# A change to a kernel

A Trainium2 kernel in Tile for eight cores. Each change is traced through the code before it is run; then its result is given, and at the end why.

## The inputs

From the reference program:

~~~python
kernel_name = 'mk_decoder_postln_d1_seqx_r4_422b66'
~~~

The reference program's inputs, by name, type and shape, before any split over the cores:

~~~text
x: bfloat16 [16, 128, 1024]
ctx_4096: bfloat16 [16, 128, 1024]
L0_attn_W_in: bfloat16 [4096, 1024]
L0_attn_conv_w: bfloat16 [2048, 4]
L0_attn_conv_b: bfloat16 [2048]
L0_attn_W_x: bfloat16 [96, 2048]
L0_attn_W_dt: bfloat16 [2048, 64]
L0_attn_b_dt: bfloat16 [2048]
L0_attn_A_log: bfloat16 [2048, 16]
L0_attn_D: bfloat16 [2048]
L0_attn_W_out: bfloat16 [1024, 2048]
L0_xattn_Wq: bfloat16 [512, 128]
L0_xattn_Wk: bfloat16 [512, 128]
L0_xattn_Wv: bfloat16 [512, 128]
L0_xattn_Wo: bfloat16 [128, 512]
L0_xattn_bo: bfloat16 [128]
L0_xattn_g: bfloat16 [1, 128, 1]
L0_ffn_router_w: bfloat16 [4, 1024]
L0_ffn_A: bfloat16 [4, 16, 1024]
L0_ffn_B: bfloat16 [4, 1024, 16]
~~~

## The kernel

This version passes the check below. Parts that the changes do not touch are left out, as marked.

~~~python
import contextlib
import math
import concourse.bass as bass
import concourse.tile as tile
from concourse import mybir
from concourse.masks import make_identity
from concourse.kernels.custom_comms.mesh import tile_mesh_allgather_device
BF = mybir.dt.bfloat16
F32 = mybir.dt.float32
ACT = mybir.ActivationFunctionType
ALU = mybir.AluOpType
AX = mybir.AxisListType
P = 128
H = 1024
DIN = 2048
KT = 16
N = 16
R = 64
NB = 2
HB = 8
def input_shard_spec():
    r = ("core_a", "core_b", "hbm")
    return {"x": (r, None, None), "ctx_4096": (r, None, None)}
def kernel(tc, ins, outs):
# ... lines 25 to 29 left out
    ):
        def st(shape, dt, name, tag=None, bufs=1):
            return cp.tile(shape, dt, name=name, tag=tag or name, bufs=bufs)
        def ps(tag, name, dt=F32, bufs=2):
            w = 512 if dt == F32 else 1024
            return pp.tile([P, w], dt, name=name, tag=tag, bufs=bufs)
        TAGS = {"pb": 2, "y": 1, "f": 1, "wo": 4}
# ... lines 37 to 40 left out
        def rps(which, name, dt=F32):
            lst, k = rot[which]
            rot[which][1] += 1
            t = lst[k % len(lst)]
            return ps(t, name, dt, TAGS[t])
        E = mybir.EngineType
# ... lines 47 to 50 left out
        WqT = st([P, 1, 512], BF, "WqT")
        WoT = st([P, 4, P], BF, "WoT")
        ctxTt = st([P, NB, HB, P], BF, "ctxTt")
        ctxT = [ctxTt[:, b] for b in range(NB)]
        wxT = st([P, KT, 96], BF, "wxT")
        ctx = st([P, NB, H], BF, "ctx")
        wv = st([P, 4, P], BF, "wv")
        smallw = st([16, 6 * P], BF, "smallw")
        alog = st([16, P, N], BF, "alog", "dB")
        wdt = st([P, KT, R], BF, "wdt")
        wdtT = st([R + 1, DIN], BF, "wdtT")
# ... lines 62 to 95 left out
        ident = st([P, P], BF, "ident")
# ... lines 97 to 109 left out
        hsel = st([P, 4, 8], BF, "hsel")
# ... lines 111 to 114 left out
        hselT = st([8, 512], BF, "hselT")
        nhselT = st([8, 512], BF, "nhselT")
# ... lines 117 to 120 left out
        NA = 2
# ... lines 122 to 127 left out
        kq = [(b, k, hf) for b in range(NB) for k in range(4) for hf in range(2)]
        def kmax():
            if kq:
                b, k, hf = kq.pop(0)
                pk = rps("pro", "kps")
                pe.matmul(pk[:], WkT[:, 0, k * P:(k + 1) * P], ctx[:, b, hf * 512:(hf + 1) * 512], start=True, stop=True)
                dve.tensor_reduce(mx2[:, b, k, hf:hf + 1], pk[:], AX.X, ALU.max)
        for _ in range(3):
            kmax()
        cvec = st([P, 6, KT], F32, "cvec")
        pt = rps("pro", "cvps", BF)
        for j in range(4):
            pe.transpose(pt[:, j * KT:(j + 1) * KT], smallw[:, 0:512].rearrange("k (p j) -> k j p", j=4)[:, j, :], ident[0:16, 0:16])
        for j in range(2):
            pe.transpose(pt[:, (4 + j) * KT:(5 + j) * KT], smallw[:, 512 + j * P:512 + (j + 1) * P], ident[0:16, 0:16])
        dve.tensor_copy(cvec[:].rearrange("p a b -> p (a b)"), pt[:, 0:6 * KT])
        for _ in range(3):
            kmax()
        nA = st([P, KT, N], F32, "nA")
        pt = rps("pro", "alps", BF)
        for n in range(N):
            pe.transpose(pt[:, n * KT:(n + 1) * KT], alog[:, :, n], ident[0:16, 0:16])
        act.activation(nA[:].rearrange("p k n -> p n k"), pt[:, 0:N * KT].rearrange("p (n k) -> p n k", n=N), ACT.Exp)
        act.preload_act_table_set("silu_and_others")
        for _ in range(2):
            kmax()
        u = st([P, KT, NB, P], BF, "u")
        cvd_t = st([P, 2, 2, 4, P], BF, "cvd_t", "gh")
        acc_t = st([P, 2, 2, NB, P], F32, "acc_t", "Cb")
        pssm = ps("y", "pssm", F32, 1)
        Dd = st([P, KT, P], BF, "Dd")
        convd = {}
        for s_ in range(1, 8, 2):
            if s_ == 5:
                pool.tensor_scalar(nA[:], nA[:], -1.0, None, ALU.mult)
            convd[s_] = cvd_t[:, (s_ // 2) % 2]
        def build_convd(s_):
            for j in range(2):
                for jj in range(4):
                    pool.tensor_scalar(convd[s_][:, j, jj, :], ident[:], cvec[:, jj, 2 * s_ + j:2 * s_ + j + 1], None, ALU.mult)
        build_convd(1)
        build_convd(3)
        def ssm_mm(kt):
            for b in range(NB):
                pe.matmul(pssm[:, b * 96:(b + 1) * 96], u[:, kt, b, :], wxT[:, kt, :], start=(kt == 0 and b == 0), stop=(kt == KT - 1), skip_group_check=True)
        def in_proj(s_):
            pi = rps("pro", "inps")
            for j in range(2):
                kt = 2 * s_ + j
                for hb in range(HB):
                    pe.matmul(pi[:, j * 256:(j + 1) * 256], win[kt // 4][:, hb, (kt % 4) * P:(kt % 4 + 1) * P], xT[:, hb, :], start=(hb == 0), stop=(hb == HB - 1))
            act.activation(xpads[s_ % 3][:, :, :, 3:], pi[:].rearrange("p (k b t) -> p k b t", k=2, b=NB), ACT.Copy)
        def conv(s_):
            xpad = xpads[s_ % 3]
            if s_ % 2:
                pc = rps("pro", "cvps2")
                for j in range(2):
                    for jj in range(4):
                        pe.matmul(pc[:, j * 256:(j + 1) * 256], convd[s_][:, j, jj, :], xpad[:, j, :, jj:jj + P], start=(jj == 0), stop=(jj == 3))
                srcs = [pc[:, j * 256:(j + 1) * 256].rearrange("p (b t) -> p b t", b=NB) for j in range(2)]
                if s_ + 4 < 8:
                    build_convd(s_ + 4)
            else:
                acc = acc_t[:, (s_ // 2) % 2]
                for j in range(2):
                    kt = 2 * s_ + j
                    dve.tensor_scalar(acc[:, j], xpad[:, j, :, 0:P], cvec[:, 0, kt:kt + 1], None, ALU.mult)
                    for jj in range(1, 4):
                        dve.scalar_tensor_tensor(acc[:, j], xpad[:, j, :, jj:jj + P], cvec[:, jj, kt:kt + 1], acc[:, j], ALU.mult, ALU.add)
                srcs = [acc[:, j] for j in range(2)]
            for j in range(2):
                kt = 2 * s_ + j
                act.activation(u[:, kt, :, :], srcs[j], ACT.Silu, bias=cvec[:, 4, kt:kt + 1])
        def wdt_tr(g4):
            pt = rps("pro", "wdtps", BF)
            for j in range(8):
                pe.transpose(pt[0:R, j * P:(j + 1) * P], wdt[:, g4 * 8 + j, :], ident[:])
            dve.tensor_copy(wdtT[0:R, g4 * 1024:(g4 + 1) * 1024], pt[0:R, :])
        for s_ in range(8):
            in_proj(s_)
            if s_ >= 1:
                conv(s_ - 1)
            kmax()
            if s_ >= 3:
                ssm_mm(2 * s_ - 6)
                ssm_mm(2 * s_ - 5)
        ssm_mm(10)
        ssm_mm(11)
        conv(7)
        act.preload_act_table_set("softplus")
        wdt_tr(0)
        ssm_mm(12)
        ssm_mm(13)
        wdt_tr(1)
        ssm_mm(14)
        ssm_mm(15)
        for kt in range(KT):
            pool.tensor_scalar(Dd[:, kt, :], ident[:], cvec[:, 5, kt:kt + 1], None, ALU.mult)
        ssm = st([P, NB, 96], F32, "ssm")
        dve.tensor_copy(ssm[:].rearrange("p b c -> p (b c)"), pssm[:, 0:192])
        sq = st([P, NB, 96], F32, "sq")
        dve.tensor_tensor(sq[:], ssm[:], ssm[:], ALU.mult)
        ssq = st([P, 3, NB], F32, "ssq")
        rms = st([P, 3, NB], F32, "rms")
        dve.tensor_reduce(ssq[:, 0, :], sq[:, :, 0:R], AX.X, ALU.add)
        dve.tensor_scalar(ssq[:, 0, :], ssq[:, 0, :], 1.0 / R, 1e-6, ALU.mult, ALU.add)
        pool.tensor_tensor(rms[:, 0, :], ssq[:, 0, :], c_mh[:, 0:2], ALU.pow)
        dve.tensor_reduce(ssq[:, 1:3, :].rearrange("p a b -> p b a"), sq[:, :, R:96].rearrange("p b (a n) -> p b a n", a=2), AX.X, ALU.add)
        dve.tensor_scalar(ssq[:, 1:3, :], ssq[:, 1:3, :], 1.0 / N, 1e-6, ALU.mult, ALU.add)
        pool.tensor_tensor(rms[:, 1:3, :].rearrange("p a b -> p (a b)"), ssq[:, 1:3, :].rearrange("p a b -> p (a b)"), c_mh[:, 0:4], ALU.pow)
        tsn = st([P, NB, R], BF, "tsn")
        Bf = st([P, NB, N], F32, "Bf")
        Cf = st([P, NB, N], BF, "Cf")
        for b in range(NB):
            dve.tensor_scalar(tsn[:, b, :], ssm[:, b, 0:R], rms[:, 0, b:b + 1], None, ALU.mult)
        pt = rps("pro", "tsps", BF)
        for b in range(NB):
            pe.transpose(pt[0:R, b * P:(b + 1) * P], tsn[:, b, :], ident[:])
        dve.tensor_copy(tsT[0:R, :, :].rearrange("p b t -> p (b t)"), pt[0:R, 0:256])
        for b in range(NB):
            dve.tensor_scalar(Cf[:, b, :], ssm[:, b, R + N:96], rms[:, 2, b:b + 1], None, ALU.mult)
        for b in range(NB):
            dve.tensor_scalar(Bf[:, b, :], ssm[:, b, R:R + N], rms[:, 1, b:b + 1], None, ALU.mult)
# ... lines 251 to 253 left out
        Cb = st([P, NB, N, P], BF, "Cb")
        dB = st([P, NB, N, P], BF, "dB")
        CT = st([32, P], BF, "CT")
        def dt_part(k2):
            pd = rps("pro", "dtps")
            for j in range(2):
                kt = 2 * k2 + j
                pe.matmul(pd[:, j * 256:(j + 1) * 256], wdtT[:, kt * P:(kt + 1) * P], tsT[:].rearrange("p b t -> p (b t)"), start=True, stop=True)
            act.activation(dt[:, 2 * k2:2 * k2 + 2, :, :].rearrange("p k b t -> p (k b t)"), pd[:], ACT.Softplus)
        def dtu_mul(k2, eng):
            eng.tensor_tensor(dtu[k2][:], dt[:, 2 * k2:2 * k2 + 2, :, :], u[:, 2 * k2:2 * k2 + 2, :, :], ALU.mult)
        def dtu_tr(k2, eng, which="fill"):
            pt = rps(which, "dtuTps", BF)
            for b in range(NB):
                for j in range(2):
                    pe.transpose(pt[:, (b * 2 + j) * P:(b * 2 + j + 1) * P], dtu[k2][:, j, b, :], ident[:])
            dtuT[k2] = st([P, NB, 256], BF, f"dtuT{k2}", "dtuT", 3)
            o, i = dtuT[k2][:], pt[:, 0:512].rearrange("p (b d) -> p b d", b=2)
            if eng is act:
                act.activation(o, i, ACT.Copy)
            else:
                eng.tensor_copy(o, i)
        def build_dB(b, q):
            for n in range(4 * q, 4 * q + 4):
                dve.tensor_scalar(dB[:, b, n, :], ident[:], Bf[:, b, n:n + 1], None, ALU.mult)
        def build_Cb(b, q, eng):
            pc = rps("fill", "cbps")
            for n in range(4):
                pe.matmul(pc[:, n * P:(n + 1) * P], onehot[:, b * N + 4 * q + n, :], CT[:], start=True, stop=True)
            o = Cb[:, b, 4 * q:4 * q + 4, :].rearrange("p n t -> p (n t)")
            if eng is act:
                act.activation(o, pc[:], ACT.Copy)
            else:
                eng.tensor_copy(o, pc[:])
        def do_a(kt, n):
            act.activation(a_buf[kt % NA][:, :, n, 1:P], dt[:, kt, :, 1:P], ACT.Exp, scale=nA[:, kt, n:n + 1])
        dt_part(0)
        pt = rps("pro", "CTps", BF)
        pe.transpose(pt[0:32, 0:P], Cf[:].rearrange("p b n -> p (b n)"), ident[:])
        build_dB(0, 0)
        dve.tensor_copy(CT[:], pt[0:32, 0:P])
        dtu_mul(0, dve)
        build_dB(0, 1)
        for k2 in range(1, 8):
            dt_part(k2)
            if k2 == 1:
                dtu_tr(0, dve)
            if k2 <= 3:
                dtu_mul(k2, pool)
        build_dB(1, 0)
        act.preload_act_table_set("exp_and_others")
        for n in range(4):
            do_a(0, n)
        build_Cb(0, 0, dve)
        build_Cb(0, 1, act)
        for n in range(4, 8):
            do_a(0, n)
        build_dB(1, 1)
        build_Cb(1, 0, dve)
        early = {
            0: [lambda: build_Cb(1, 1, act)],
            1: [lambda: build_dB(0, 2), lambda: build_Cb(0, 2, act)],
            2: [lambda: build_dB(0, 3), lambda: build_Cb(0, 3, act)],
            3: [lambda: build_dB(1, 2), lambda: build_Cb(1, 2, act), lambda: dtu_mul(4, dve)],
            4: [lambda: build_dB(1, 3), lambda: build_Cb(1, 3, act), lambda: dtu_mul(5, dve)],
            5: [lambda: dtu_mul(6, dve)],
            6: [lambda: dtu_mul(7, dve)],
        }
        gth = {}
        gh = st([P, KT, NB, P], BF, "gh")
        MT = [st([P, 4, P], BF, f"MT{b}") for b in range(NB)]
        W2 = st([P, 8, P], BF, "W2")
        rAT = st([P, HB, 68], BF, "rAT")
        BTt = st([P, H], BF, "BT", "wxT")
        BT = BTt[0:R, :]
# ... lines 329 to 338 left out
        for i in range(2):
            tr(out=woutT[i][:], in_=ins["L0_attn_W_out"][i * 512:(i + 1) * 512, :])
        def gate(k2):
            box = []
            def part(z):
                j, hh = z // 2, z % 2
                if z == 0:
                    box.append(rps("fill", "gtps"))
                pi = box[0]
                kt = 2 * k2 + j
                for hb in range(hh * 4, hh * 4 + 4):
                    pe.matmul(pi[:, j * 256:(j + 1) * 256], wing[kt // 4][:, hb, (kt % 4) * P:(kt % 4 + 1) * P], xT[:, hb, :], start=(hb == 0), stop=(hb == HB - 1))
                if z == 3:
                    act.activation(gh[:, 2 * k2:2 * k2 + 2, :, :].rearrange("p k b t -> p (k b t)"), pi[:], ACT.Copy, scale=0.5)
            return [lambda z=z: part(z) for z in range(4)]
        def gtanh(k2):
            gth[k2] = st([P, 512], BF, f"gth{k2}", "gth", 2)
            act.activation(gth[k2][:], gh[:, 2 * k2:2 * k2 + 2, :, :].rearrange("p k b t -> p (k b t)"), ACT.Tanh)
        def f_w2(o2_):
            pw = rps("fill", "w2ps")
            for k in range(4):
                pe.matmul(pw[:, k * P:(k + 1) * P], wv[o2_ * 64:o2_ * 64 + 64, k, :], WoT[o2_ * 64:o2_ * 64 + 64, k, :], start=True, stop=True)
            act.activation(W2[:].rearrange("p (k o) c -> p o k c", o=2)[:, o2_], pw[:].rearrange("p (k c) -> p k c", k=4), ACT.Copy)
        def f_misc():
            dve.tensor_scalar(gsc[:], gg[:], math.sqrt(128.0), None, ALU.mult)
            dve.tensor_tensor(bog[:], bo[:], gsc[:], ALU.mult)
            dve.tensor_copy(bof[:], bo[:])
            pt = rps("fill", "hselps", BF)
            for k in range(4):
                pe.transpose(pt[0:8, k * P:(k + 1) * P], hsel[:, k, :], ident[:])
            act.activation(hselT[:], pt[0:8, 0:512], ACT.Copy)
            act.activation(nhselT[:], pt[0:8, 0:512], ACT.Copy, scale=-1.0)
        def f_rA():
            pt = rps("fill", "rAps", BF)
            for hb in range(HB):
                pe.transpose(pt[:, hb * 68:(hb + 1) * 68], rA[0:68, hb * P:(hb + 1) * P], ident[0:68, 0:68])
            act.activation(rAT[:].rearrange("p a b -> p (a b)"), pt[:, 0:HB * 68], ACT.Copy)
        def f_BT():
            pt = rps("fill", "BTps", BF)
            for hb in range(HB):
                pe.transpose(pt[0:R, hb * P:(hb + 1) * P], Bn[:, hb, :, :].rearrange("p e r -> p (e r)"), ident[:])
            act.activation(BT, pt[0:R, :], ACT.Copy, scale=4.0)
        def ctx_items(b):
            mxb = st([P, 4], BF, f"mxb{b}")
            nmx = st([1, 512], BF, f"nmx{b}", "nmx", 1)
            kh = st([P, HB, 512], BF, f"kh{b}", "kh")
            G = st([P, 512], BF, f"G{b}", "G", 1)
            rks = st([P, 4], F32, f"rks{b}")
            def f0():
                dve.tensor_tensor(mxb[:], mx2[:, b, :, 0], mx2[:, b, :, 1], ALU.max)
                pt = rps("fill", "mxps", BF)
                for k in range(4):
                    pe.transpose(pt[0:1, k * P:(k + 1) * P], mxb[:, k:k + 1], ident[:])
                act.activation(nmx[:], pt[0:1, 0:512], ACT.Copy, scale=-1.0)
            def f1(t8):
                pk = rps("fill", "khps")
                pe.matmul(pk[:], ctx[:, b, t8 * P:(t8 + 1) * P], WkT[:, 0, :], start=True, stop=False)
                pe.matmul(pk[:], ones[0:1, :], nmx[:], start=False, stop=True)
                act.activation(kh[:, t8, :], pk[:], ACT.Exp)
            box = []
            def f2(hh):
                if hh == 0:
                    box.append(rps("fill", "gps"))
                for t8 in range(hh * 4, hh * 4 + 4):
                    pe.matmul(box[0][:], ctxT[b][:, t8, :], kh[:, t8, :], start=(t8 == 0), stop=(t8 == 7))
                if hh == 1:
                    act.activation(G[:], box[0][:], ACT.Copy)
            def f3():
                pks = rps("fill", "ksps")
                for k in range(4):
                    for t8 in range(8):
                        pe.matmul(pks[:, k:k + 1], kh[:, t8, k * P:(k + 1) * P], ones[:, 0:1], start=(t8 == 0), stop=(t8 == 7))
                dve.reciprocal(rks[:], pks[:, 0:4])
                dve.tensor_scalar(rks[:], rks[:], 64 ** -0.5, None, ALU.mult)
            def f4():
                pm = rps("fill", "mps")
                for h in range(8):
                    k, o = h // 2, (h % 2) * 64
                    pe.matmul(pm[o:o + 64, k * P:(k + 1) * P], G[:, h * 64:(h + 1) * 64], W2[:, h, :], start=True, stop=True)
                for k in range(4):
                    act.activation(MT[b][:, k, :], pm[:, k * P:(k + 1) * P], ACT.Copy, scale=rks[:, k:k + 1])
            return [f0] + [(lambda t8=t8: f1(t8)) for t8 in range(8)] + [lambda: f2(0), lambda: f2(1), f3, f4]
        ev = []
        for k2 in range(1, 8):
            ev.append((16 * k2 - 9 - (k2 > 4) * 4 * (k2 - 4), lambda k2=k2: dtu_tr(k2, act, "fill" if k2 < 5 else "f")))
        for k2 in range(8):
            for z, f in enumerate(gate(k2)):
                ev.append((3 + 7.5 * k2 + 1.8 * z, f))
            ev.append((16 * k2 + 10, lambda k2=k2: gtanh(k2)))
        misc = [lambda: f_w2(0), lambda: f_w2(1), f_misc] + ctx_items(0) + ctx_items(1) + [f_rA, f_BT]
        for i_, f in enumerate(misc):
            ev.append((7.5 + 1.8 * i_, f))
        ev.sort(key=lambda z: z[0])
        WO0 = 68
        yg = gh
        NU = KT * 8
        LAG = 5
        def unit(i):
            kt, w = i // 8, i % 8
            p, z = w // 2, w % 2
            hf, b = (p // 2, p % 2) if kt < KT - 1 else (p % 2, p // 2)
            return kt, hf, b, 2 * hf + z
        pbt, hct, wo = {}, {}, []
        ybank = ps("y", "ybank", F32, 1)
        xtok = st([P, NB, H], BF, "xtok", "ctx")
        def do_b(i):
            kt, hf, b, q = unit(i)
            pbt[i] = ps("pb", "pbps", F32, 2)
            pe.matmul(pbt[i][:], dtuT[kt // 2][:, b, (kt % 2) * P:(kt % 2 + 1) * P], dB[:, b, 4 * q:4 * q + 4, :], start=True, stop=True)
        hbox = []
        def do_scan(i):
            kt, hf, b, q = unit(i)
            if i % 2 == 0:
                hbox.append(st([P, 1024], BF, "h", "h", 3))
            h = hbox[-1]
            z = i % 2
# ... lines 455 to 464 left out
        def ycols(kt, b):
            return (kt % 2) * 256 + b * P
        def do_nsum(i):
            kt, hf, b, q = unit(i)
            if i % 8 == 0:
                c = ycols(kt, 0)
                pe.matmul(ybank[:, c:c + 256], Dd[:, kt, :], u[:, kt, :, :], start=True, stop=False, skip_group_check=True)
            hc = hct.pop(i)
            c = ycols(kt, b)
            for n in range(4):
                pe.matmul(ybank[:, c:c + P], ident[:], hc[:, n * P:(n + 1) * P], start=False, stop=(q == 3 and n == 3), skip_group_check=True)
        def do_gate(kt, b0, nb, eng):
            t2 = st([P, 256], BF, "t2", "t2", 2)
            c = ycols(kt, b0)
            g0 = (kt % 2) * 256 + b0 * P
            dve.scalar_tensor_tensor(t2[:, 0:nb * P], gth[kt // 2][:, g0:g0 + nb * P], 1.0, ybank[:, c:c + nb * P], ALU.add, ALU.mult)
            eng.tensor_tensor(yg[:, kt, b0:b0 + nb, :].rearrange("p b t -> p (b t)"), t2[:, 0:nb * P], gh[:, kt, b0:b0 + nb, :].rearrange("p b t -> p (b t)"), ALU.mult)
        def wo_start():
            for b in range(NB):
                for hf in range(2):
                    t = ps("wo", f"wops{b}{hf}", F32, 4)
                    pe.matmul(t[:], ident[:], xtok[:, b, hf * 512:(hf + 1) * 512], start=True, stop=False)
                    wo.append(t)
        def wo_mm(kt, z):
            b, hf = z // 2, z % 2
            pe.matmul(wo[z][:], yg[:, kt, b, :], woutT[hf][:, kt, :], start=False, stop=(kt == KT - 1))
        wk = 0
        do_b(0)
        for i in range(NU):
# ... lines 494 to 496 left out
            do_scan(i)
            for f in early.pop(i, []):
                f()
            if kt == 0 and w < 2:
                for n in range(8 + 4 * w, 12 + 4 * w):
                    do_a(0, n)
            if kt + 1 < KT:
                do_a(kt + 1, 2 * w)
                do_a(kt + 1, 2 * w + 1)
            if i - LAG >= 0:
                do_nsum(i - LAG)
            while ev and i >= ev[0][0]:
                ev.pop(0)[1]()
            if i == WO0 - 2:
                sp.dma_start(out=xtok[:], in_=x_in[:, :, :].rearrange("b t h -> t b h"))
            if w == LAG and kt >= 1:
                do_gate(kt - 1, 0, NB, pool)
            if i == WO0:
                wo_start()
            elif i > WO0:
                for _ in range(2 if i > NU - 8 else 1):
                    if wk // 4 <= (i - LAG - 2) // 8 - 1 and wk < 4 * (KT - 1):
                        wo_mm(wk // 4, wk % 4)
                        wk += 1
        while ev:
            ev.pop(0)[1]()
        act.preload_act_table_set("natural_log_exp_and_others")
        L_ = KT - 1
        for i in range(NU - LAG, NU - 4):
            do_nsum(i)
        do_gate(L_, 0, 1, dve)
        while wk < 4 * (KT - 1):
            wo_mm(wk // 4, wk % 4)
            wk += 1
        wo_mm(L_, 0)
        wo_mm(L_, 1)
        for i in range(NU - 4, NU):
            do_nsum(i)
        do_gate(L_, 1, 1, dve)
        wo_mm(L_, 2)
        wo_mm(L_, 3)
        HF = [slice(0, 512), slice(512, 1024)]
        x12 = st([P, 4, H], BF, "x12", "dB")
        x1 = [x12[:, b, :] for b in range(NB)]
        x2 = [x12[:, 2 + b, :] for b in range(NB)]
        et = st([P, 2, 4, 512], BF, "et", "Cb")
        et2 = st([P, 2, 4, 512], BF, "et2", "u")
        t8k = st([P, 4, H], BF, "t8k", "dt")
        o2t = st([P, 4, 2, 512], BF, "o2t", "kh")
        rst = st([P, 2, 512], BF, "rst", "W2")
        lst = st([P, 2, 512], F32, "lst", "ctxTt")
        rnt = st([P, 4, 512], F32, "rnt", "abuf0")
        mt2 = st([P, NB, H], BF, "mt2", "wdtT")
        def ln_stats(st6, src, hf):
            dve.bn_stats(st6[:, hf, :], src)
        def ln_scale(st6, b, tag):
            mv = st([P, 2], F32, f"mv{tag}{b}")
            dve.bn_aggr(mv[:], st6[:].rearrange("p a b -> p (a b)"))
            lv = st([P, 3], F32, f"lv{tag}{b}")
            act.activation(lv[:, 0:1], mv[:, 1:2], ACT.Ln, bias=c_eps[:, 0:1])
            act.activation(lv[:, 1:2], lv[:, 0:1], ACT.Exp, scale=-0.5)
            dve.tensor_scalar(lv[:, 2:3], mv[:, 0:1], lv[:, 1:2], -1.0, ALU.mult, ALU.mult)
            return mv, lv
        def ln_apply(lv, out_ap, src, eng, mv):
            if eng is act:
                act.activation(out_ap, src, ACT.Identity, bias=lv[:, 2:3], scale=lv[:, 1:2])
            else:
                dve.tensor_scalar(out_ap, src, mv[:, 0:1], lv[:, 1:2], ALU.subtract, ALU.mult)
        r2 = {}
        st6b = [st([P, 2, 6], F32, f"st6b{b}") for b in range(NB)]
        def ln1(b):
            st6 = st([P, 2, 6], F32, f"st6a{b}")
            for hf in range(2):
                ln_stats(st6, wo[b * 2 + hf][:], hf)
            mv, lv = ln_scale(st6, b, "a")
            yield
            for hf in range(2):
                ln_apply(lv, x1[b][:, HF[hf]], wo[b * 2 + hf][:], act if hf == 0 else dve, mv)
            yield
        def half(b, hf):
            sl = HF[hf]
            e = (et if b == 0 else et2)[:, hf]
            o2, sq2 = o2t[:, b * 2 + hf, 0, :], o2t[:, b * 2 + hf, 1, :]
            rn = rnt[:, b * 2 + hf, :]
            rs = rst[0:8, hf, :]
            ls = lst[0:8, hf, :]
            m = mt2[0:8, b, sl]
            nmax = st([P, 4, 8], BF, f"nmax{b}{hf}")
            for t4 in range(4):
                t8 = hf * 4 + t4
                pq = rps("any", "qps")
                pe.matmul(pq[:], x1[b][:, t8 * P:(t8 + 1) * P], WqT[:, 0, :], start=True, stop=True)
                dve.tensor_reduce(nmax[:, t4, :], pq[:].rearrange("p (h d) -> p h d", h=8), AX.X, ALU.max)
            yield
            pt = rps("any", "mxT", BF)
            for t4 in range(4):
                pe.transpose(pt[0:8, t4 * P:(t4 + 1) * P], nmax[:, t4, :], ident[:])
            act.activation(m, pt[0:8, 0:512], ACT.Copy)
            yield
            for k in range(4):
                pq = rps("any", "q2ps")
                pe.matmul(pq[:], WqT[:, 0, k * P:(k + 1) * P], x1[b][:, sl], start=True, stop=False)
                pe.matmul(pq[:], nhselT[:, k * P:(k + 1) * P], m, start=False, stop=True)
                act.activation(e[:, k, :], pq[:], ACT.Exp)
            yield
            psm = rps("any", "smps")
            for k in range(4):
                pe.matmul(psm[0:8, :], hsel[:, k, :], e[:, k, :], start=(k == 0), stop=(k == 3))
            act.activation(ls, psm[0:8, :], ACT.Ln)
            act.activation(rs, ls, ACT.Exp, scale=-1.0)
            yield
            for k in range(4):
                pr = rps("any", "rbps")
                pe.matmul(pr[:], hselT[:, k * P:(k + 1) * P], rs, start=True, stop=True)
                dve.tensor_tensor(e[:, k, :], pr[:], e[:, k, :], ALU.mult)
            yield
            po = rps("any", "o2ps")
            for k in range(4):
                pe.matmul(po[:], MT[b][:, k, :], e[:, k, :], start=(k == 0), stop=(k == 3))
            act.activation(sq2, po[:], ACT.Square, bias=bof[:])
            act.activation(o2, po[:], ACT.Identity, bias=bog[:], scale=gsc[:])
            yield
            pn = rps("any", "nps")
            pe.matmul(pn[:], ones[:], sq2, start=True, stop=True)
            act.activation(rn, pn[:], ACT.Ln)
            act.activation(rn, rn, ACT.Exp, scale=-0.5)
            dve.scalar_tensor_tensor(o2, rn, 1e12, o2, ALU.min, ALU.mult)
            yield
            pr = rps("any", "r2ps")
            pe.matmul(pr[:], ident[:], x1[b][:, sl], start=True, stop=False)
            pe.matmul(pr[:], ident[:], o2, start=False, stop=True)
            ln_stats(st6b[b], pr[:], hf)
            r2[b, hf] = pr
            yield
        def post(b):
            mv, lv = ln_scale(st6b[b], b, "b")
            yield
            for hf in range(2):
                ln_apply(lv, x2[b][:, HF[hf]], r2[b, hf][:], act if hf == 0 else dve, mv)
            pt = rps("any", "x2T", BF)
            for hb in range(HB):
                pe.transpose(pt[:, hb * P:(hb + 1) * P], x2[b][:, hb * P:(hb + 1) * P], ident[:])
            x2T = t8k[:, b, :].rearrange("p (a c) -> p a c", a=HB)
            act.activation(t8k[:, b, 0:512], pt[:, 0:512], ACT.Copy)
            dve.tensor_copy(t8k[:, b, 512:1024], pt[:, 512:1024])
            yield
            pl = rps("any", "lmps")
            for hb in range(HB):
                pe.matmul(pl[:, 0:68], x2T[:, hb, :], rAT[:, hb, :], start=(hb == 0), stop=(hb == HB - 1))
            lm = st([P, 68], F32, f"lm{b}")
            dve.tensor_copy(lm[:], pl[:, 0:68])
            lg = lm[:, 64:68]
            nm = st([P, 4], F32, f"nm{b}")
            dve.tensor_reduce(nm[:, 0:1], lg, AX.X, ALU.max, negate=True)
            ex = st([P, 4], F32, f"ex{b}")
            act.activation(ex[:], lg, ACT.Exp, bias=nm[:, 0:1])
            l_j = lg.unsqueeze(1).to_broadcast([P, 4, 4])
            l_e = lg.unsqueeze(2).to_broadcast([P, 4, 4])
            gt = st([P, 4, 4], F32, f"gt{b}")
            eq = st([P, 4, 4], F32, f"eq{b}")
            dve.tensor_tensor(eq[:], l_j, l_e, ALU.is_equal)
            dve.tensor_tensor(gt[:], l_j, l_e, ALU.is_gt)
            dve.tensor_tensor(eq[:], eq[:], trilt[:], ALU.mult)
            dve.tensor_tensor(gt[:], gt[:], eq[:], ALU.add)
            rk = st([P, 4], F32, f"rk{b}")
            dve.tensor_reduce(rk[:], gt[:], AX.X, ALU.add)
            gv = st([P, 4], F32, f"gv{b}")
            dve.scalar_tensor_tensor(gv[:], rk[:], 1.5, ex[:], ALU.is_lt, ALU.mult)
            yield
            dve.tensor_reduce(nm[:, 1:2], gv[:], AX.X, ALU.add)
            dve.reciprocal(nm[:, 2:3], nm[:, 1:2])
            gm = st([P, 4, 16], BF, f"gm{b}")
            dve.scalar_tensor_tensor(gm[:], lm[:, 0:64].rearrange("p (e r) -> p e r", e=4), nm[:, 2:3], gv[:].unsqueeze(2).to_broadcast([P, 4, 16]), ALU.mult, ALU.mult)
            yield
            pt = rps("any", "gmT", BF)
            pe.transpose(pt[0:R, 0:P], gm[:].rearrange("p e r -> p (e r)"), ident[:])
            gmT = st([R, P], BF, f"gmT{b}")
            dve.tensor_copy(gmT[:], pt[0:R, 0:P])
            yield
            st6 = st([P, 2, 6], F32, f"st6c{b}")
            r3 = []
            for hf in range(2):
                pd = rps("any", "dlps")
                pe.matmul(pd[:], ident[:], x2[b][:, HF[hf]], start=True, stop=False)
                pe.matmul(pd[:], gmT[:], BT[:, HF[hf]], start=False, stop=True)
                ln_stats(st6, pd[:], hf)
                r3.append(pd)
            yield
            mv, lv = ln_scale(st6, b, "c")
            mine = t8k[:, 2 + b, :]
            for hf in range(2):
                ln_apply(lv, mine[:, HF[hf]], r3[hf][:], act if hf == 0 else dve, mv)
            yield
        def run(gens):
            return [g for g in gens if next(g, 1) is None]
        l0, l1 = ln1(0), ln1(1)
        run([l0])
        run([l0, l1])
        h00, h01, h10, h11 = half(0, 0), half(0, 1), half(1, 0), half(1, 1)
        run([h00, l1])
        live = [h00, h01]
        step = 0
        p0 = p1 = None
        done0 = done1 = False
        while live or p0 is None or p1 is None:
            live = run(live)
            step += 1
            if step == 1:
                live.append(h10)
            if step == 2:
                live.append(h11)
            if p0 is None and (0, 0) in r2 and (0, 1) in r2:
                p0 = post(0)
                live.append(p0)
            if p1 is None and (1, 0) in r2 and (1, 1) in r2:
                p1 = post(1)
                live.append(p1)
        ms.close()
        for b in range(NB):
            mine = t8k[:, 2 + b, :]
# ... lines 717 to 723 left out
~~~

## The check

Each version is built for the chip and then run in the instruction-level simulator with its race detector on. The run must end, and the outputs must be finite and agree with the reference within bounds. A version can fail by a data race, a semaphore race, a deadlock, NaN or inf, wrong values, a read of memory that it has not written, or a refusal by the build. The simulator fills memory that was never written with NaN and refuses most reads of bytes that still belong to an earlier tile. Tile gives a tile its slot at its first write; tiles of one tag take their slots in the order in which the code first writes them, while other ready work may be reordered; a deadlock over slots is found when the kernel is built. The race detector takes semaphore waits and drains, with what follows from them, as order. Queue order serves between TensorE's matmuls and transposes, except in the row-tile case below; on another engine it does not order a compute instruction's write after an earlier compute instruction's read, whatever the distance. It also counts as data races, when nothing orders them, two engines on one PSUM bank and 32-partition quadrant, reads included; two matmuls from different row tiles of one tiling mode into one bank and quadrant; and two Pool instructions in which different Q7 cores both read or both write the same 16 partitions, the cores being counted from each operand's start partition. A wait on an engine's compute instruction covers its earlier compute instructions. Most reads of SBUF or PSUM bytes last written under another tensor's name are refused, padding included.

## Change 1, to the kernel above

~~~diff
--- before.py
+++ after.py
@@ -141,16 +141,15 @@
         for j in range(2):
             pe.transpose(pt[:, (4 + j) * KT:(5 + j) * KT], smallw[:, 512 + j * P:512 + (j + 1) * P], ident[0:16, 0:16])
         dve.tensor_copy(cvec[:].rearrange("p a b -> p (a b)"), pt[:, 0:6 * KT])
-        for _ in range(3):
+        for _ in range(4):
             kmax()
         nA = st([P, KT, N], F32, "nA")
-        pt = rps("pro", "alps", BF)
-        for n in range(N):
-            pe.transpose(pt[:, n * KT:(n + 1) * KT], alog[:, :, n], ident[0:16, 0:16])
-        act.activation(nA[:].rearrange("p k n -> p n k"), pt[:, 0:N * KT].rearrange("p (n k) -> p n k", n=N), ACT.Exp)
-        act.preload_act_table_set("silu_and_others")
-        for _ in range(2):
-            kmax()
+        def neg_a():
+            pt = rps("pro", "alps", BF)
+            for n in range(N):
+                pe.transpose(pt[:, n * KT:(n + 1) * KT], alog[:, :, n], ident[0:16, 0:16])
+            act.activation(nA[:].rearrange("p k n -> p n k"), pt[:, 0:N * KT].rearrange("p (n k) -> p n k", n=N), ACT.Exp)
+            act.preload_act_table_set("silu_and_others")
         u = st([P, KT, NB, P], BF, "u")
         cvd_t = st([P, 2, 2, 4, P], BF, "cvd_t", "gh")
         acc_t = st([P, 2, 2, NB, P], F32, "acc_t", "Cb")
@@ -205,9 +204,13 @@
             dve.tensor_copy(wdtT[0:R, g4 * 1024:(g4 + 1) * 1024], pt[0:R, :])
         for s_ in range(8):
             in_proj(s_)
+            if s_ == 0:
+                neg_a()
             if s_ >= 1:
                 conv(s_ - 1)
             kmax()
+            if s_ == 2:
+                kmax()
             if s_ >= 3:
                 ssm_mm(2 * s_ - 6)
                 ssm_mm(2 * s_ - 5)
@@ -236,7 +239,7 @@
         dve.tensor_scalar(ssq[:, 1:3, :], ssq[:, 1:3, :], 1.0 / N, 1e-6, ALU.mult, ALU.add)
         pool.tensor_tensor(rms[:, 1:3, :].rearrange("p a b -> p (a b)"), ssq[:, 1:3, :].rearrange("p a b -> p (a b)"), c_mh[:, 0:4], ALU.pow)
         tsn = st([P, NB, R], BF, "tsn")
-        Bf = st([P, NB, N], F32, "Bf")
+        Bf = st([P, NB, N], BF, "Bf")
         Cf = st([P, NB, N], BF, "Cf")
         for b in range(NB):
             dve.tensor_scalar(tsn[:, b, :], ssm[:, b, 0:R], rms[:, 0, b:b + 1], None, ALU.mult)
@@ -274,8 +277,8 @@
             else:
                 eng.tensor_copy(o, i)
         def build_dB(b, q):
-            for n in range(4 * q, 4 * q + 4):
-                dve.tensor_scalar(dB[:, b, n, :], ident[:], Bf[:, b, n:n + 1], None, ALU.mult)
+            qs = slice(4 * q, 4 * q + 4)
+            dve.tensor_tensor(dB[:, b, qs, :], ident[:].unsqueeze(1).to_broadcast([P, 4, P]), Bf[:, b, qs].unsqueeze(2).to_broadcast([P, 4, P]), ALU.mult)
         def build_Cb(b, q, eng):
             pc = rps("fill", "cbps")
             for n in range(4):
@@ -290,34 +293,32 @@
         dt_part(0)
         pt = rps("pro", "CTps", BF)
         pe.transpose(pt[0:32, 0:P], Cf[:].rearrange("p b n -> p (b n)"), ident[:])
-        build_dB(0, 0)
         dve.tensor_copy(CT[:], pt[0:32, 0:P])
         dtu_mul(0, dve)
-        build_dB(0, 1)
+        build_dB(0, 0)
         for k2 in range(1, 8):
             dt_part(k2)
-            if k2 == 1:
-                dtu_tr(0, dve)
-            if k2 <= 3:
+            if k2 == 3:
+                dtu_tr(0, dve, "pro")
+                build_dB(0, 1)
+                build_dB(1, 0)
+            if k2 < 7:
                 dtu_mul(k2, pool)
-        build_dB(1, 0)
         act.preload_act_table_set("exp_and_others")
         for n in range(4):
             do_a(0, n)
         build_Cb(0, 0, dve)
-        build_Cb(0, 1, act)
+        build_dB(1, 1)
         for n in range(4, 8):
             do_a(0, n)
-        build_dB(1, 1)
-        build_Cb(1, 0, dve)
+        build_Cb(0, 1, dve)
         early = {
-            0: [lambda: build_Cb(1, 1, act)],
+            0: [lambda: build_Cb(1, 0, act), lambda: build_Cb(1, 1, act)],
             1: [lambda: build_dB(0, 2), lambda: build_Cb(0, 2, act)],
-            2: [lambda: build_dB(0, 3), lambda: build_Cb(0, 3, act)],
-            3: [lambda: build_dB(1, 2), lambda: build_Cb(1, 2, act), lambda: dtu_mul(4, dve)],
-            4: [lambda: build_dB(1, 3), lambda: build_Cb(1, 3, act), lambda: dtu_mul(5, dve)],
-            5: [lambda: dtu_mul(6, dve)],
-            6: [lambda: dtu_mul(7, dve)],
+            2: [lambda: build_dB(0, 3), lambda: build_Cb(0, 3, dve)],
+            3: [lambda: build_dB(1, 2), lambda: build_Cb(1, 2, act)],
+            4: [lambda: build_dB(1, 3), lambda: build_Cb(1, 3, act)],
+            5: [lambda: dtu_mul(7, dve)],
         }
         gth = {}
         gh = st([P, KT, NB, P], BF, "gh")
@@ -369,67 +370,68 @@
             act.activation(hselT[:], pt[0:8, 0:512], ACT.Copy)
             act.activation(nhselT[:], pt[0:8, 0:512], ACT.Copy, scale=-1.0)
         def f_rA():
-            pt = rps("fill", "rAps", BF)
+            pt = rps("f", "rAps", BF)
             for hb in range(HB):
                 pe.transpose(pt[:, hb * 68:(hb + 1) * 68], rA[0:68, hb * P:(hb + 1) * P], ident[0:68, 0:68])
             act.activation(rAT[:].rearrange("p a b -> p (a b)"), pt[:, 0:HB * 68], ACT.Copy)
         def f_BT():
-            pt = rps("fill", "BTps", BF)
+            pt = rps("f", "BTps", BF)
             for hb in range(HB):
                 pe.transpose(pt[0:R, hb * P:(hb + 1) * P], Bn[:, hb, :, :].rearrange("p e r -> p (e r)"), ident[:])
             act.activation(BT, pt[0:R, :], ACT.Copy, scale=4.0)
-        def ctx_items(b):
+        def ctx_items(b, wh):
             mxb = st([P, 4], BF, f"mxb{b}")
             nmx = st([1, 512], BF, f"nmx{b}", "nmx", 1)
             kh = st([P, HB, 512], BF, f"kh{b}", "kh")
-            G = st([P, 512], BF, f"G{b}", "G", 1)
+            G = st([P, 512], BF, f"G{b}", "smallw", 1)
             rks = st([P, 4], F32, f"rks{b}")
             def f0():
                 dve.tensor_tensor(mxb[:], mx2[:, b, :, 0], mx2[:, b, :, 1], ALU.max)
-                pt = rps("fill", "mxps", BF)
+                pt = rps(wh, "mxps", BF)
                 for k in range(4):
                     pe.transpose(pt[0:1, k * P:(k + 1) * P], mxb[:, k:k + 1], ident[:])
                 act.activation(nmx[:], pt[0:1, 0:512], ACT.Copy, scale=-1.0)
             def f1(t8):
-                pk = rps("fill", "khps")
+                pk = rps(wh, "khps")
                 pe.matmul(pk[:], ctx[:, b, t8 * P:(t8 + 1) * P], WkT[:, 0, :], start=True, stop=False)
                 pe.matmul(pk[:], ones[0:1, :], nmx[:], start=False, stop=True)
                 act.activation(kh[:, t8, :], pk[:], ACT.Exp)
             box = []
             def f2(hh):
                 if hh == 0:
-                    box.append(rps("fill", "gps"))
+                    box.append(rps(wh, "gps"))
                 for t8 in range(hh * 4, hh * 4 + 4):
                     pe.matmul(box[0][:], ctxT[b][:, t8, :], kh[:, t8, :], start=(t8 == 0), stop=(t8 == 7))
                 if hh == 1:
                     act.activation(G[:], box[0][:], ACT.Copy)
             def f3():
-                pks = rps("fill", "ksps")
+                pks = rps(wh, "ksps")
                 for k in range(4):
                     for t8 in range(8):
                         pe.matmul(pks[:, k:k + 1], kh[:, t8, k * P:(k + 1) * P], ones[:, 0:1], start=(t8 == 0), stop=(t8 == 7))
                 dve.reciprocal(rks[:], pks[:, 0:4])
                 dve.tensor_scalar(rks[:], rks[:], 64 ** -0.5, None, ALU.mult)
             def f4():
-                pm = rps("fill", "mps")
+                pm = rps(wh, "mps")
                 for h in range(8):
                     k, o = h // 2, (h % 2) * 64
                     pe.matmul(pm[o:o + 64, k * P:(k + 1) * P], G[:, h * 64:(h + 1) * 64], W2[:, h, :], start=True, stop=True)
                 for k in range(4):
                     act.activation(MT[b][:, k, :], pm[:, k * P:(k + 1) * P], ACT.Copy, scale=rks[:, k:k + 1])
             return [f0] + [(lambda t8=t8: f1(t8)) for t8 in range(8)] + [lambda: f2(0), lambda: f2(1), f3, f4]
+        WO0 = 66
         ev = []
         for k2 in range(1, 8):
-            ev.append((16 * k2 - 9 - (k2 > 4) * 4 * (k2 - 4), lambda k2=k2: dtu_tr(k2, act, "fill" if k2 < 5 else "f")))
+            ev.append((16 * k2 - 9, lambda k2=k2: dtu_tr(k2, act, "fill" if k2 < 5 else "f")))
         for k2 in range(8):
             for z, f in enumerate(gate(k2)):
-                ev.append((3 + 7.5 * k2 + 1.8 * z, f))
-            ev.append((16 * k2 + 10, lambda k2=k2: gtanh(k2)))
-        misc = [lambda: f_w2(0), lambda: f_w2(1), f_misc] + ctx_items(0) + ctx_items(1) + [f_rA, f_BT]
-        for i_, f in enumerate(misc):
-            ev.append((7.5 + 1.8 * i_, f))
+                ev.append((5 + 7 * k2 + 1.75 * z, f))
+            ev.append((16 * k2 + 11.5, lambda k2=k2: gtanh(k2)))
+        for i_, f in enumerate([lambda: f_w2(0), lambda: f_w2(1), f_misc] + ctx_items(0, "fill")):
+            ev.append((11 + 3 * i_, f))
+        for i_, f in enumerate(ctx_items(1, "f") + [f_rA, f_BT]):
+            ev.append((WO0 + 4 + 3.4 * i_ - (1.7 if i_ == 10 else 0), f))
         ev.sort(key=lambda z: z[0])
-        WO0 = 68
         yg = gh
         NU = KT * 8
         LAG = 5
@@ -440,7 +442,7 @@
             return kt, hf, b, 2 * hf + z
         pbt, hct, wo = {}, {}, []
         ybank = ps("y", "ybank", F32, 1)
-        xtok = st([P, NB, H], BF, "xtok", "ctx")
+        xtok = st([P, NB, H], BF, "xtok", "wdtT")
         def do_b(i):
             kt, hf, b, q = unit(i)
             pbt[i] = ps("pb", "pbps", F32, 2)
@@ -503,7 +505,7 @@
             if kt + 1 < KT:
                 do_a(kt + 1, 2 * w)
                 do_a(kt + 1, 2 * w + 1)
-            if i - LAG >= 0:
+            if 0 <= i - LAG < NU - 6:
                 do_nsum(i - LAG)
             while ev and i >= ev[0][0]:
                 ev.pop(0)[1]()
@@ -518,12 +520,13 @@
                     if wk // 4 <= (i - LAG - 2) // 8 - 1 and wk < 4 * (KT - 1):
                         wo_mm(wk // 4, wk % 4)
                         wk += 1
+            if i == NU - 2:
+                do_nsum(NU - 6)
+                do_nsum(NU - 5)
         while ev:
             ev.pop(0)[1]()
         act.preload_act_table_set("natural_log_exp_and_others")
         L_ = KT - 1
-        for i in range(NU - LAG, NU - 4):
-            do_nsum(i)
         do_gate(L_, 0, 1, dve)
         while wk < 4 * (KT - 1):
             wo_mm(wk // 4, wk % 4)
@@ -532,21 +535,19 @@
         wo_mm(L_, 1)
         for i in range(NU - 4, NU):
             do_nsum(i)
-        do_gate(L_, 1, 1, dve)
-        wo_mm(L_, 2)
-        wo_mm(L_, 3)
+        def last_gate():
+            do_gate(L_, 1, 1, dve)
+            wo_mm(L_, 2)
+            wo_mm(L_, 3)
         HF = [slice(0, 512), slice(512, 1024)]
         x12 = st([P, 4, H], BF, "x12", "dB")
         x1 = [x12[:, b, :] for b in range(NB)]
         x2 = [x12[:, 2 + b, :] for b in range(NB)]
-        et = st([P, 2, 4, 512], BF, "et", "Cb")
-        et2 = st([P, 2, 4, 512], BF, "et2", "u")
+        eT = [st([P, 4, H], BF, "eT0", "Cb"), st([P, 4, H], BF, "eT1", "u")]
         t8k = st([P, 4, H], BF, "t8k", "dt")
         o2t = st([P, 4, 2, 512], BF, "o2t", "kh")
-        rst = st([P, 2, 512], BF, "rst", "W2")
-        lst = st([P, 2, 512], F32, "lst", "ctxTt")
         rnt = st([P, 4, 512], F32, "rnt", "abuf0")
-        mt2 = st([P, NB, H], BF, "mt2", "wdtT")
+        rrt = st([P, NB, H], F32, "rrt", "abuf1")
         def ln_stats(st6, src, hf):
             dve.bn_stats(st6[:, hf, :], src)
         def ln_scale(st6, b, tag):
@@ -562,7 +563,7 @@
                 act.activation(out_ap, src, ACT.Identity, bias=lv[:, 2:3], scale=lv[:, 1:2])
             else:
                 dve.tensor_scalar(out_ap, src, mv[:, 0:1], lv[:, 1:2], ALU.subtract, ALU.mult)
-        r2 = {}
+        r2 = set()
         st6b = [st([P, 2, 6], F32, f"st6b{b}") for b in range(NB)]
         def ln1(b):
             st6 = st([P, 2, 6], F32, f"st6a{b}")
@@ -573,46 +574,44 @@
             for hf in range(2):
                 ln_apply(lv, x1[b][:, HF[hf]], wo[b * 2 + hf][:], act if hf == 0 else dve, mv)
             yield
+        def item(b, t8):
+            pq = rps("any", "qps")
+            nmax = st([P, 8], BF, f"nmax{b}{t8}", "nmax", 4)
+            pe.matmul(pq[:], x1[b][:, t8 * P:(t8 + 1) * P], WqT[:, 0, :], start=True, stop=True, skip_group_check=True)
+            dve.tensor_reduce(nmax[:], pq[:].rearrange("p (h d) -> p h d", h=8), AX.X, ALU.max)
+            yield
+            pt = rps("any", "mxT", BF)
+            m = st([8, P], BF, f"m{b}{t8}", "m8", 4)
+            pe.transpose(pt[0:8, 0:P], nmax[:], ident[:])
+            act.activation(m[:], pt[0:8, 0:P], ACT.Copy)
+            yield
+            ee = st([P, 2, 512], BF, f"ee{b}{t8}", "h", 3)
+            pe.matmul(pq[:], m[:], nhselT[:], start=False, stop=True, skip_group_check=True)
+            act.activation(ee[:, 0, :], pq[:], ACT.Exp)
+            yield
+            rs = st([P, 2, 8], F32, f"rs{b}{t8}", "rs", 4)
+            e3 = ee[:, 0, :].rearrange("p (h d) -> p h d", h=8)
+            dve.tensor_reduce(rs[:, 0, :], e3, AX.X, ALU.add)
+            dve.reciprocal(rs[:, 1, :], rs[:, 0, :])
+            pool.tensor_tensor(ee[:, 1, :].rearrange("p (h d) -> p h d", h=8), e3, rs[:, 1, :].unsqueeze(2).to_broadcast([P, 8, 64]), ALU.mult)
+            yield
+            yield
+            pt = rps("any", "eTps", BF)
+            for k in range(4):
+                pe.transpose(pt[:, k * P:(k + 1) * P], ee[:, 1, k * P:(k + 1) * P], ident[:])
+            o, i_ = eT[b][:, :, t8 * P:(t8 + 1) * P], pt[:, 0:512].rearrange("p (k n) -> p k n", k=4)
+            if t8 % 2 == 0:
+                act.activation(o, i_, ACT.Copy)
+            else:
+                dve.tensor_copy(o, i_)
+            yield
         def half(b, hf):
             sl = HF[hf]
-            e = (et if b == 0 else et2)[:, hf]
             o2, sq2 = o2t[:, b * 2 + hf, 0, :], o2t[:, b * 2 + hf, 1, :]
             rn = rnt[:, b * 2 + hf, :]
-            rs = rst[0:8, hf, :]
-            ls = lst[0:8, hf, :]
-            m = mt2[0:8, b, sl]
-            nmax = st([P, 4, 8], BF, f"nmax{b}{hf}")
-            for t4 in range(4):
-                t8 = hf * 4 + t4
-                pq = rps("any", "qps")
-                pe.matmul(pq[:], x1[b][:, t8 * P:(t8 + 1) * P], WqT[:, 0, :], start=True, stop=True)
-                dve.tensor_reduce(nmax[:, t4, :], pq[:].rearrange("p (h d) -> p h d", h=8), AX.X, ALU.max)
-            yield
-            pt = rps("any", "mxT", BF)
-            for t4 in range(4):
-                pe.transpose(pt[0:8, t4 * P:(t4 + 1) * P], nmax[:, t4, :], ident[:])
-            act.activation(m, pt[0:8, 0:512], ACT.Copy)
-            yield
-            for k in range(4):
-                pq = rps("any", "q2ps")
-                pe.matmul(pq[:], WqT[:, 0, k * P:(k + 1) * P], x1[b][:, sl], start=True, stop=False)
-                pe.matmul(pq[:], nhselT[:, k * P:(k + 1) * P], m, start=False, stop=True)
-                act.activation(e[:, k, :], pq[:], ACT.Exp)
-            yield
-            psm = rps("any", "smps")
-            for k in range(4):
-                pe.matmul(psm[0:8, :], hsel[:, k, :], e[:, k, :], start=(k == 0), stop=(k == 3))
-            act.activation(ls, psm[0:8, :], ACT.Ln)
-            act.activation(rs, ls, ACT.Exp, scale=-1.0)
-            yield
-            for k in range(4):
-                pr = rps("any", "rbps")
-                pe.matmul(pr[:], hselT[:, k * P:(k + 1) * P], rs, start=True, stop=True)
-                dve.tensor_tensor(e[:, k, :], pr[:], e[:, k, :], ALU.mult)
-            yield
             po = rps("any", "o2ps")
             for k in range(4):
-                pe.matmul(po[:], MT[b][:, k, :], e[:, k, :], start=(k == 0), stop=(k == 3))
+                pe.matmul(po[:], MT[b][:, k, :], eT[b][:, k, sl], start=(k == 0), stop=(k == 3))
             act.activation(sq2, po[:], ACT.Square, bias=bof[:])
             act.activation(o2, po[:], ACT.Identity, bias=bog[:], scale=gsc[:])
             yield
@@ -620,19 +619,18 @@
             pe.matmul(pn[:], ones[:], sq2, start=True, stop=True)
             act.activation(rn, pn[:], ACT.Ln)
             act.activation(rn, rn, ACT.Exp, scale=-0.5)
+            yield
             dve.scalar_tensor_tensor(o2, rn, 1e12, o2, ALU.min, ALU.mult)
-            yield
-            pr = rps("any", "r2ps")
-            pe.matmul(pr[:], ident[:], x1[b][:, sl], start=True, stop=False)
-            pe.matmul(pr[:], ident[:], o2, start=False, stop=True)
-            ln_stats(st6b[b], pr[:], hf)
-            r2[b, hf] = pr
+            pool.tensor_tensor(rrt[:, b, sl], o2, x1[b][:, sl], ALU.add)
+            yield
+            ln_stats(st6b[b], rrt[:, b, sl], hf)
+            r2.add((b, hf))
             yield
         def post(b):
             mv, lv = ln_scale(st6b[b], b, "b")
             yield
             for hf in range(2):
-                ln_apply(lv, x2[b][:, HF[hf]], r2[b, hf][:], act if hf == 0 else dve, mv)
+                ln_apply(lv, x2[b][:, HF[hf]], rrt[:, b, HF[hf]], act if hf == 0 else dve, mv)
             pt = rps("any", "x2T", BF)
             for hb in range(HB):
                 pe.transpose(pt[:, hb * P:(hb + 1) * P], x2[b][:, hb * P:(hb + 1) * P], ident[:])
@@ -691,26 +689,34 @@
             return [g for g in gens if next(g, 1) is None]
         l0, l1 = ln1(0), ln1(1)
         run([l0])
-        run([l0, l1])
-        h00, h01, h10, h11 = half(0, 0), half(0, 1), half(1, 0), half(1, 1)
-        run([h00, l1])
-        live = [h00, h01]
-        step = 0
-        p0 = p1 = None
-        done0 = done1 = False
-        while live or p0 is None or p1 is None:
+        last_gate()
+        run([l0])
+        live = []
+        tick = 0
+        queue = [(b, t8) for b in range(NB) for t8 in range(8)]
+        nfin = {}
+        posted = set()
+        while queue or live or len(posted) < NB:
             live = run(live)
-            step += 1
-            if step == 1:
-                live.append(h10)
-            if step == 2:
-                live.append(h11)
-            if p0 is None and (0, 0) in r2 and (0, 1) in r2:
-                p0 = post(0)
-                live.append(p0)
-            if p1 is None and (1, 0) in r2 and (1, 1) in r2:
-                p1 = post(1)
-                live.append(p1)
+            if queue:
+                b, t8 = queue.pop(0)
+                g = item(b, t8)
+                next(g)
+                def fin(g=g, b=b, hf=t8 // 4):
+                    yield from g
+                    nfin[b, hf] = nfin.get((b, hf), 0) + 1
+                live.append(fin())
+            if tick < 2:
+                run([l1])
+            for b in range(NB):
+                for hf in range(2):
+                    if nfin.get((b, hf)) == 4:
+                        nfin[b, hf] = 0
+                        live.insert(0, half(b, hf))
+                if b not in posted and (b, 0) in r2 and (b, 1) in r2:
+                    posted.add(b)
+                    live.insert(0, post(b))
+            tick += 1
         ms.close()
         for b in range(NB):
             mine = t8k[:, 2 + b, :]
~~~

### Trace

1. The diff in order.
 - kmax count goes 3 to 4. The nA transposes, Exp and table preload move into `neg_a()`; two kmax calls go.
 - `neg_a()` is called at `s_ == 0` after `in_proj(0)`; one extra kmax runs at `s_ == 2`.
 - `Bf` becomes BF. `build_dB` becomes one broadcast `tensor_tensor` per quarter.
 - dB, Cb, dtu and early work is reordered; more `dtu_mul` goes to Pool.
 - `ctx_items(b, wh)`: item set 1, f_rA and f_BT use PSUM "f". `G` takes tag "smallw". Event times change and WO0 is 66.
 - `xtok` takes tag "wdtT"; the last nsums move; `last_gate` is deferred.
 - `eT` takes tags "Cb" and "u"; `rrt` takes "abuf1"; mt2, rst and lst go.
 - The `half` softmax becomes `item(b, t8)`; a new tick loop drives it.

2. kmax count. `kq` has 2*4*2 = 16 entries. Before: 3+3+2+8 = 16. After: 3+4+8+1 = 16. All of mx2 is still written before `f0` reads it. This closes on the count.

3. Who writes nA, and who reads it? `nA = st([P, KT, N], F32, "nA")` stays where it was. Its writer, `act.activation(nA[:].rearrange("p k n -> p n k"), ..., ACT.Exp)`, now sits in the body of `neg_a`, which is only defined at that point. The unchanged lines that follow allocate u, cvd_t, acc_t, pssm and Dd, then run `for s_ in range(1, 8, 2):` with s_ = 1, 3, 5, 7. At s_ = 5 the code issues `pool.tensor_scalar(nA[:], nA[:], -1.0, None, ALU.mult)` at once; the loop is plain Python. `neg_a()` is called only later, in `for s_ in range(8)`, after `in_proj(0)`.

4. Can scheduling put the Exp ahead of that negation? Dependencies are tracked in the order the instructions are traced. The negation is traced first: its read of nA has no earlier writer, and it is the first write, so it gives nA its slot. The later Exp writes the same bytes and is ordered after it. No printed line writes nA between allocation and the negation. nA has its own tag (name "nA", tag None), so no earlier tile under a shared tag supplies bytes either. Pool therefore reads 128 x 256 F32 values that nothing has written. This holds on every schedule.

5. What would follow if that read were tolerated? Exp then overwrites nA with exp(A_log), positive, and no later printed line negates it. `do_a` uses `scale=nA[:, kt, n:n + 1]` with softplus dt, so the decays would exceed 1. That is a second consequence of the same move, and it comes later.

6. `build_dB`: ident is [P,128] unsqueezed to [P,4,128], and Bf[:, b, qs] is [P,4] unsqueezed and broadcast to [P,4,128]. Both are SBUF operands from partition 0, hence one quadrant, so the Trainium skill's VectorE hang condition on two SBUF inputs is not met. Each off-diagonal product is zero, and a diagonal value rounded to BF once in Bf equals the one formerly rounded in dB. Every quarter is built before its `do_b`: (0,0), (0,1), (1,0) and (1,1) before the unit loop, the rest in early 1 to 4. For kt = 0, unit 4 is hf = 1, b = 0, q = 2, and early 1 and 2 precede it.

7. "f" with one buffer: is a box held across another allocation? ctx_items(1) times are 70 + 3.4*i_. f2(0) is i_ = 9 at 100.6, firing at i = 101; f2(1) is i_ = 10 at 70 + 34 - 1.7 = 102.3, firing at 103. dtu_tr(7) has key 16*7-9 = 103 and sorts after 102.3. dtu_tr(6) is at 87, outside the box. No "f" tile is opened between the two halves, which the sort key settles.

8. "fill" before WO0 = 66: gate(7) ends at 5+49+5.25 = 59.25; ctx_items(0) ends at 11+3*15 = 56; dtu_tr(4) is at 55. The gate(2) box [19, 24.25] meets 20, 23 and dtu_tr(2) at 23, so four tiles are open at most. The rotation list itself is among the lines left out.

9. Shared tags. G is 1024 bytes against smallw's 1536; smallw was last read by the cvec transposes. xtok is 4096 bytes, like wdtT, which dt_part(7) reads last, before the DMA at i = 64. ctx remains live for ctx_items(1), and xtok no longer sits on it. eT0 and eT1 are 8192 bytes each, matching Cb and u. rrt is 8192 bytes; abuf1's shape is left out.

10. `item` timing. Item i starts at tick i, writes ee at i+2 and its transposes read ee at i+5. Item i+3 writes its ee at i+5, later in the same `run(live)` since older items stand first. Three buffers of "h" just suffice. nmax, m8 and rs live two ticks or fewer within four buffers.

11. pq accumulation. The first matmul has start=True, DVE reads the bank, then `start=False` adds `m.T @ nhselT`. pq stays open from tick i to i+2; at most about six other "any" tiles open in that span. By the Trainium skill (PSUM), the set bits make the second matmul accumulate. Orientation is tokens by (h d), and the transposes restore [qdim, column] for `MT[b]`. It holds.

12. `last_gate` runs after l0's first step and before any "any" tile; l1 finishes at tick 1, after three "any" tiles, where the old code opened four. The moved nsums, NU-6 and NU-5 at i = 126, precede `do_gate(L_, 0, 1, dve)`. Nothing fails here.

13. Weighing. Steps 6 to 12 show no fault on the printed lines. Steps 3 and 4 give a certain one: Pool negates nA before the Exp that fills it, so never-written SBUF is read early, ahead of the un-negated decay of step 5. The forecast is a read of unwritten memory as the first failure, with NaN or wrong values as what the same move would show otherwise.

Verdict before the run: it reads memory that it has not written, or goes out of bounds (chance of passing: 3 in 100).

### Result

The version read memory that it had not written, or went out of bounds.

~~~text
concourse.bass_interp.WorkerFailure: Worker process crashed during simulation: 1 (exit code 1), 2 (exit code 1), 3 (exit code 1), 4 (exit code 1), 5 (exit code 1), 6 (exit code 1), 7 (exit code 1), 8 (exit code 1)
Worker 1 raised RuntimeError: Attempt to read data for sbuf tensor nA_222 (id: 41) accessed memory that's uninitialized
(The other workers' errors are in this exception's `raised`, and on stderr.)
~~~

## Trying a fix

Steps 3 and 4 found this fault. The tensor `nA_222` is `nA`, and the refused read is that of the Pool negation issued at `s_ == 5` while `convd` is filled, before `neg_a()` runs. The negation belongs inside `neg_a`, after its Exp, which also restores the sign from step 5.

~~~diff
--- before.py
+++ after.py
@@ -150,4 +150,5 @@
                 pe.transpose(pt[:, n * KT:(n + 1) * KT], alog[:, :, n], ident[0:16, 0:16])
             act.activation(nA[:].rearrange("p k n -> p n k"), pt[:, 0:N * KT].rearrange("p (n k) -> p n k", n=N), ACT.Exp)
+            pool.tensor_scalar(nA[:], nA[:], -1.0, None, ALU.mult)
             act.preload_act_table_set("silu_and_others")
         u = st([P, KT, NB, P], BF, "u")
@@ -158,6 +159,4 @@
         convd = {}
         for s_ in range(1, 8, 2):
-            if s_ == 5:
-                pool.tensor_scalar(nA[:], nA[:], -1.0, None, ALU.mult)
             convd[s_] = cvd_t[:, (s_ // 2) % 2]
         def build_convd(s_):
~~~

The Exp becomes the first write of `nA`, the negation follows it once, and every `do_a` comes later, so both the unwritten read and the wrong sign go. No tile or byte is added. What remains is a second fault in the rest of change 1: the "any" rotation under `item`, the reused tags, or a left-out line that shares `dtu` slots. The printed lines show none. Chance of passing: 85 in 100.

The patched version passed the check.

The pass confirms that the Exp now fills `nA` before the negation, and that the rest of change 1 holds under this check; the patched version was not run on a chip. The patch cures the fault: one negation still runs, now inside `neg_a`, after the Exp and before the table preload. It gives up no part of the change, and no second place needs mending.

## Why change 1 failed

The check refuses most reads of memory that nothing has written, this one included, and Tile orders conflicting accesses to one tensor as the code issues them. Before the change, the Exp stood above the `range(1, 8, 2)` loop, so the same negation line was issued after it.

A chip would be harmed too (not run): Pool would negate leftover bytes, the Exp would then overwrite them, and the decay factors would exceed 1, by the code alone.

The trace in hindsight. The forecast was right. Steps 3 and 4 decided it, and step 5's second consequence went with the same patch. Step 10's spans hold: `ee` is written at i+2 and read at i+5. Step 11 calls the rows of `pq` tokens; the matmul contracts over the partitions of `x1[b]`, which are the tokens, so the rows are columns of `x1[b]`. That slip did not touch the verdict. Step 8 left the rotation list open and step 9 the shape behind "abuf1", both in left-out lines. The failing run does not settle them; the patched version, which differs only in the negation's place, passed with both as they are.

To carry over. When a tile's filling write is moved into a function called later, find every in-place update and read of that tile that stayed behind, and check that each is still traced after the new call.
